# Two-layer graph network with attention, linear attention and routed experts

A Trainium2 kernel in raw Bass, and a series of changes to it. Each change is traced through the code, then its result is given.

The kernel keeps 1250 rows of 512 values as ten tiles of 125 partitions in `XR` and passes them through attention, graph, linear-attention and expert stages. Float32 operands are cut into a high and a low float32r part, and `mm3` multiplies them with three matmuls that accumulate in PSUM. Each engine has a `Queue` that records instructions with their semaphore waits and increments; a token is a semaphore and a count, and `Ring` objects hand out buffers and PSUM banks together with the tokens that must be awaited before reuse. The layer-0 attention runs over four pairs of heads: `weights_of` forms the exponentials of a unit, `apply_weights` multiplies them with the values two units later, and steps that prepare the next pair fill the gaps. `barrier` separates the phases.

## The inputs

The reference program's inputs, by name, type and shape:

~~~text
x: float32 [1250, 512]
src: int32 [40000]
dst: int32 [40000]
edge_attr_64: float32 [40000, 64]
L0_gnn_W_l: float32 [512, 512]
L0_gnn_b_l: float32 [512]
L0_gnn_W_r: float32 [512, 512]
L0_gnn_gamma: float32 [512]
L0_gnn_beta: float32 [512]
L0_mix_W_qk: float32 [1024, 512]
L0_ffn_attn_norm_w: float32 [512]
L0_ffn_wq: float32 [512, 512]
L0_ffn_wk: float32 [512, 512]
L0_ffn_wv: float32 [512, 512]
L0_ffn_wo: float32 [512, 512]
L0_ffn_ffn_norm_w: float32 [512]
L0_ffn_router_w: float32 [512, 8]
L0_ffn_w1: float32 [8, 512, 2048]
L0_ffn_w2: float32 [8, 2048, 512]
L1_gnn_u: float32 [1, 16]
L1_gnn_W1: float32 [576, 1024]
L1_gnn_b1: float32 [1024]
L1_gnn_W2: float32 [1024, 512]
L1_gnn_b2: float32 [512]
L1_mix_w_qkv: float32 [512, 1536]
L1_mix_proj_mat: float32 [8, 64, 64]
L1_mix_w_proj: float32 [512, 512]
L1_mix_b_proj: float32 [512]
L1_ffn_router_w: float32 [512, 8]
L1_ffn_w1: float32 [8, 512, 256]
L1_ffn_b1: float32 [8, 256]
L1_ffn_w2: float32 [8, 256, 512]
L1_ffn_b2: float32 [8, 512]
~~~

## The kernel

This version passes the check below. Parts that the changes do not touch are left out, as marked.

~~~python
from contextlib import ExitStack
import concourse.bass as bass
from concourse import mybir
F32 = mybir.dt.float32
FR = mybir.dt.float32r
BF = mybir.dt.bfloat16
F16 = mybir.dt.float16
I32 = mybir.dt.int32
U32 = mybir.dt.uint32
ALU = mybir.AluOpType
ACT = mybir.ActivationFunctionType
AX = mybir.AxisListType
N = 1250
D = 512
P = 125
NT = 10
NE = 40000
NST = 40
KT = 8
CH = [(0, 418), (418, 416), (834, 416)]
GROUPS = ((0, 384), (384, 128), (512, 384), (896, 384))
EXP_ROWS = 1280
CAP = 512
SLAB = 1024
NSTG = 3
NSPL = 3
BIG = float(2 ** 33)
C5 = [(0, 500), (500, 500), (1000, 250)]
class Queue:
    def __init__(self, sem):
        self.sem, self.chain = sem, False
        self.n = 0
        self.items = []
        self.stack = []
        self.seen = {}
        self.pending = []
        self.regs = {}
    def op(self, fn, after=(), inc=True, sem=None, dma=None):
        waits = list(after) + self.pending
        self.pending = []
# ... lines 41 to 59 left out
        return (self.sem, self.n)
    def last(self):
        if self.items and self.items[-1][0] == "op" and self.items[-1][3] is None:
            k, w, f, _, _ = self.items[-1]
            self.items[-1] = (k, w, f, self.sem, 1)
            self.n += 1
        return (self.sem, self.n)
    def load(self, names, flags):
        self.flush()
        self.items.append(("load", list(zip(names, flags))))
    def begin_if(self, flag, idle=None):
        self.flush()
        self.stack.append(((self.items, self.n, dict(self.seen), flag, idle), []))
        self.items = []
    def end_if(self):
        self.last()
        (outer, n0, seen, flag, idle), dmas = self.stack.pop()
        body = self.items
        skipped = {}
        for d in dmas:
            skipped[d] = skipped.get(d, 0) + 16
        skip = [(d.sem, d.n - k, k) for d, k in skipped.items()]
        if self.n > n0 and idle is None:
            skip.append((self.sem, n0, self.n - n0))
        self.items = outer
        self.items.append(("if", flag, body, skip, idle if self.n > n0 else None, self.n - n0))
        self.seen = seen
    def flush(self):
        if self.pending:
            todo = [(s, v) for s, v in self.pending if self.seen.get(s, 0) < v]
            for s, v in todo:
                self.seen[s] = max(v, self.seen.get(s, 0))
            self.pending = []
            self.items.append(("wait", todo))
    def emit(self, e, items=None):
        for it in self.items if items is None else items:
            if it[0] == "op":
                for s, v in it[1]:
                    e.wait_ge(s, v)
                ins = it[2](e)
                if it[3] is not None:
                    ins.then_inc(it[3], it[4])
            elif it[0] == "wait":
                for s, v in it[1]:
                    e.wait_ge(s, v)
            elif it[0] == "load":
                for name, flag in it[1]:
                    self.regs[name] = e.value_load(flag)
            else:
                _, flag, body, skip, idle, count = it
                r = self.regs[flag] if isinstance(flag, str) else e.value_load(flag)
                with e.If(r > 0):
                    self.emit(e, body)
                with e.Else():
                    if idle is not None:
                        idle(e).then_inc(self.sem, count)
                    for s, v, k in skip:
                        if v:
                            e.wait_ge(s, v)
                        e.sem_inc(s, k)
class Stream:
    def __init__(self, sem):
        self.sem, self.n = sem, 0
class Ring:
    def __init__(self, bufs):
        self.bufs, self.i = bufs, 0
        self.free = [[] for _ in bufs]
        self.held = [False for _ in bufs]
    def get(self):
        assert not all(self.held)
        while self.held[self.i % len(self.bufs)]:
            self.i += 1
        j = self.i % len(self.bufs)
        self.i += 1
        self.held[j] = True
        return j, self.bufs[j], self.free[j]
    def put(self, j, toks):
        self.free[j] = list(toks)
        self.held[j] = False
def build(nc, a, out):
    ctx = ExitStack()
    def sem(name):
        return ctx.enter_context(nc.semaphore(name))
# ... lines 143 to 148 left out
    streams = []
    def stream(name):
        s = Stream(sem(name))
        streams.append(s)
        return s
    def alloc(st, name, shape, dt):
        return st.enter_context(nc.sbuf_tensor(name, shape, dt))
    def mm(o, l, r, start, stop, after=(), inc=False, skip=False):
        return pe.op(lambda e: nc.tensor.matmul(o, l, r, start=start, stop=stop, skip_group_check=skip),
                     after, inc)
    def mm3(o, A, B, first, last, after=(), inc=False, skip=False):
        mm(o, A[0], B[0], first, False, after, skip=skip)
        mm(o, A[0], B[1], False, False, skip=skip)
        return mm(o, A[1], B[0], False, last, inc=inc, skip=skip)
    def mm2(o, A, b, first, last, after=(), inc=False, skip=False):
        mm(o, A[0], b, first, False, after, skip=skip)
        return mm(o, A[1], b, False, last, inc=inc, skip=skip)
    def transp(o, i, idn, after=(), inc=False):
        return pe.op(lambda e: nc.tensor.transpose(o, i, idn), after, inc)
    def tt(o, x, y, op, after=(), q=None):
        return (q or dve).op(lambda e: e.tensor_tensor(o, x, y, op), after)
    def ts(o, x, s1, s2, op0, op1=None, after=(), q=None):
        if op1 is None:
            return (q or dve).op(lambda e: e.tensor_scalar(o, x, s1, None, op0), after)
        return (q or dve).op(lambda e: e.tensor_scalar(o, x, s1, s2, op0, op1), after)
    def stt(o, x, s, y, op0, op1, after=()):
        return dve.op(lambda e: e.scalar_tensor_tensor(o, x, s, y, op0, op1), after)
    def copy(o, x, after=(), q=None):
        return (q or dve).op(lambda e: e.tensor_copy(o, x), after)
    def acopy(o, x, after=()):
        return act.op(lambda e: e.copy(o, x), after)
    def actv(o, x, func, after=(), bias=0.0, scale=1.0, accum=None):
        if accum is None:
            return act.op(lambda e: e.activation(o, x, func, bias=bias, scale=scale), after)
        return act.op(lambda e: e.activation(o, x, func, bias=bias, scale=scale, accum_out=accum), after)
    def memset(o, v, q=None, after=()):
        return (q or pool).op(lambda e: e.memset(o, v), after)
    def recip(o, x, after=()):
        return dve.op(lambda e: e.reciprocal(o, x), after)
    def reduce(o, x, op, after=(), negate=False):
        return dve.op(lambda e: e.tensor_reduce(o, x, AX.X, op, negate=negate), after)
    def dma(o, i, st, after=(), q=None):
        return (q or sp).op(lambda e: e.dma_start(o, i), after, dma=st)
    def rows125(o, i, st, after=()):
        dma(o[0:120], i[0:120], st, after)
        return dma(o[120:125], i[120:125], st, after)
    def split(hi, lo, src, after=(), q=None):
        t = acopy(hi, src, after)
        return tt(lo, src, hi.bitcast(F32), ALU.subtract, [t, *after], q=q)
    def barrier():
        toks = [q.last() for q in engines if q.n or q.items]
        toks = [t for t in toks if t[1]] + [(s.sem, s.n) for s in streams if s.n]
        for q in engines:
            q.pending = list(toks)
    def chained(on):
        for q in (act, dve, pool):
            if q.chain and not on and q.n:
                q.pending = q.pending + [(q.sem, q.n)]
            q.chain = on
    XR = alloc(ctx, "XR", [128, NT, D], F32)
    WST = alloc(ctx, "WST", [128, NSTG, SLAB], F32)
    WH = alloc(ctx, "WH", [128, NSPL, SLAB], FR)
    WL = alloc(ctx, "WL", [128, NSPL, SLAB], FR)
# ... lines 212 to 221 left out
    Xs = nc.dram_tensor("Xs", (8 * EXP_ROWS, D), F32, kind="Internal").ap()
    Ys = nc.dram_tensor("Ys", (8 * EXP_ROWS, D), F32, kind="Internal").ap()
    AG = nc.dram_tensor("AG", (N, 64), F32, kind="Internal").ap()
    X1 = nc.dram_tensor("X1", (N, D), F32, kind="Internal").ap()
    PS = ctx.enter_context(nc.psum_tensor("PS", [128, 8, 512], F32))
# ... lines 227 to 229 left out
    class Slab:
        def __init__(self, i, tok):
            self.i, self.k, self.tok = i, i % NSPL, [tok]
        def part(self, off, kt, n):
            return [(WH[:, self.k, off + t * n:off + (t + 1) * n], WL[:, self.k, off + t * n:off + (t + 1) * n])
                    for t in range(kt)]
    class Slabs:
        def __init__(self, pieces):
            self.pieces = pieces
            self.loaded = self.cut = self.used = 0
            self.dtok, self.ctok = {}, {}
            self.stage_free = [[] for _ in range(NSTG)]
            self.free = [[] for _ in range(NSPL)]
            self.busy = [False] * NSPL
        def load(self):
# ... lines 245 to 258 left out
            self.loaded += 1
        def split(self):
            i = self.cut
            while self.loaded <= i:
                self.load()
            j, k = i % NSTG, i % NSPL
            assert not self.busy[k]
            self.busy[k] = True
            t = split(WH[:, k, :], WL[:, k, :], WST[:, j, :], [self.dtok[i], *self.free[k]])
            self.stage_free[j] = [t]
            self.ctok[i] = t
            self.cut += 1
            while self.loaded < i + NSTG and self.loaded < len(self.pieces):
                self.load()
        def ahead(self):
            while self.cut < min(self.used + 1, len(self.pieces)) and not self.busy[self.cut % NSPL]:
                self.split()
        def next(self):
            i = self.used
            while self.cut <= i:
                self.split()
            self.used += 1
            self.ahead()
            return Slab(i, self.ctok[i])
        def done(self, s, toks):
            self.free[s.k] = list(toks)
            self.busy[s.k] = False
            self.ahead()
    w_st = [Stream(sem(f"d_w{j}")) for j in range(NSTG)]
    def rowtiles(w):
        return w.rearrange("(k p) n -> p k n", p=128)
    def expert_slabs(w1, w2, e, F):
        s = [[(0, rowtiles(w1[e][:, 256 * c:256 * (c + 1)]))] for c in range(F // 256)]
        return s + [[(0, rowtiles(w2[e][256 * c:256 * (c + 1), :]))] for c in range(F // 256)]
# ... lines 293 to 322 left out
    def tile_stats(i, after):
        return dve.op(lambda e: e.bn_stats(st6[0:P, i, :], XR[0:P, i, :]), after)
    def norm_stats(t):
        for i in range(NT):
            t = dve.op(lambda e, i=i: e.bn_aggr(mv[0:P, i, :], st6[0:P, i, :]), [t])
        t = actv(rstd[0:P, :], mv[0:P, :, 1], ACT.Sqrt, [t, t_zf], bias=eps[0:P, :])
        return recip(rstd[0:P, :], rstd[0:P, :], [t])
    def normed(o, i, after=()):
        return ts(o, XR[0:P, i, :], mv[0:P, i, 0:1], rstd[0:P, i:i + 1], ALU.subtract, ALU.mult, after)
    def to_fm(src, ring, after):
        j, b, w = ring.get()
        for c in range(4):
            t = transp(b[:, 128 * c:128 * c + P], src[:, 128 * c:128 * (c + 1)], ident[0:P, 0:P],
                       [*after, *w], inc=c == 3)
        return j, b.rearrange("p (c n) -> p c n", c=4)[:, :, 0:P], t
    def elu1(ps, n, hi, lo, tmp, after, parts=128):
        j, t3, w = tmp.get()
        x, y = t3[0:parts, 0, 0:n], t3[0:parts, 1, 0:n]
        t = ts(x, ps, 0.0, None, ALU.min, None, [*after, *w])
        t = actv(x, x, ACT.Exp, [t])
        t_ps = stt(y, ps, 0.0, x, ALU.max, ALU.add, [t])
        t = split(hi, lo, y, [t_ps, *after])
        tmp.put(j, [t])
        return t_ps, t
    def query(c5, Wq, X, wt, Q, free, tmp, ring):
        h = c5 % 2
        o = 2 * P * c5
# ... lines 350 to 357 left out
    def mcols(sA, sB):
        r = []
        for s in (sA, sB):
            W = s.part(0, 4, 256)
            for m in range(2):
                r.append([(x[:, 128 * m:128 * (m + 1)], y[:, 128 * m:128 * (m + 1)]) for x, y in W])
        return r
# ... lines 365 to 383 left out
    def find(b, t):
        f = flt[b % 2]
        t1 = ts(f[0:P, 0, :], dstf[0:P, :], float(P * b), None, ALU.is_ge, None, [t, *f_free[b % 2]])
        t2 = stt(f[0:P, 1, :], dstf[0:P, :], float(P * (b + 1)), f[0:P, 0, :], ALU.is_lt, ALU.mult, [t1])
        t = reduce(fl[0:P, b, :], v3(f[:, 1, :]), ALU.max, [t2])
        f_free[b % 2] = [t]
        return t
# ... lines 391 to 422 left out
    ZR = alloc(mx, "ZR", [128, 128], FR)
# ... lines 424 to 433 left out
    def kv_step(i, t_k):
        k2 = i % 2
        for c in range(4):
            cs = slice(128 * c, 128 * (c + 1))
            A = (kth[k2][0:P, cs], ktl[k2][0:P, cs])
            mm3(PS[:, c, :], A, (xnh[0:P, i, :], xnl[0:P, i, :]), i == 0, i == NT - 1, [t_k])
            t = mm2(PS[:, 4, 2 * c:2 * c + 2], A, onesR[0:P, :], False, i == NT - 1, inc=c == 3, skip=True)
        kt_free[k2] = [t]
        return t
# ... lines 443 to 479 left out
    for c5 in range(5):
# ... lines 481 to 483 left out
        for h in range(2):
# ... lines 485 to 487 left out
            for c in range(4):
                A = (qth[c5 % 2][:, c, P * h:P * (h + 1)], qtl[c5 % 2][:, c, P * h:P * (h + 1)])
                t = mm3(bk2[0:P, 0:2], A, (ksh[:, c, :], ksl[:, c, :]), c == 0, c == 3, [*w, *w2, t_now, t_kv],
                        inc=c == 3)
            for c in range(4):
                A = (qth[c5 % 2][:, c, P * h:P * (h + 1)], qtl[c5 % 2][:, c, P * h:P * (h + 1)])
# ... lines 494 to 524 left out
    ZB = alloc(ed, "ZB", [128, 512], BF)
    ZF = alloc(ed, "ZF", [128, D], F32)
# ... lines 527 to 563 left out
    AC = [(0, 512), (512, 512), (1024, 226)]
    def part(b, c):
        return PS[0:P, 3 * (b % 2) + c, :]
    def idle(q, b, x):
        if q is pe:
            return lambda e: nc.tensor.matmul(part(b, 0)[:, 0:2], ZB[0:P, 0:P], ZB[0:P, 0:2], start=False, stop=False,
                                              skip_group_check=True)
        if q is act:
            return lambda e: e.copy(scr[act][0:1, 45 * b + x:45 * b + x + 1], ZB[0:1, 0:1])
        if q in scr:
            return lambda e: e.memset(scr[q][0:1, 45 * b + x:45 * b + x + 1], 0.0)
        return None
    def soft_split(hi, lo, src, after, w):
        j, f, wf = pf.get()
        shape = src.shape
# ... lines 579 to 762 left out
    def row(v):
        return v.rearrange("(o n) -> o n", o=1).to_broadcast([128, v.shape[0]])
# ... lines 765 to 771 left out
    t_n = norm_stats(t_st)
    def inv_root(o, x, after, scale=1.0):
        t = actv(o, x, ACT.Sqrt, after, bias=eps[0:P, :], scale=scale)
        return recip(o, o, [t])
# ... lines 776 to 781 left out
    for i in range(NT + 2):
# ... lines 783 to 789 left out
        if i >= 2:
            j, src, t = stages[i - 2]
            rs = slice(P * (i - 2), P * (i - 1))
            ring.put(j, [split(aTh[:, :, rs], aTl[:, :, rs], src, [t])])
    copy(swp[:], csw[:], [t_ca])
    copy(identR[:], ident[:])
    copy(sel[:], cse[:, 2:4, :], [t_ca])
    copy(half[:], cse[:, 0:2, :], [t_ca])
    copy(masks[:], cmk[:], [t_ca])
    barrier()
    pre.close()
    qh = [alloc(ph, f"qh{i}", [128, N], FR) for i in range(2)]
    ql = [alloc(ph, f"ql{i}", [128, N], FR) for i in range(2)]
    kh = [alloc(ph, f"kh{i}", [128, N], FR) for i in range(2)]
    kl = [alloc(ph, f"kl{i}", [128, N], FR) for i in range(2)]
    mrow = alloc(ph, "mrow", [128, N], FR)
    vh = alloc(ph, "vh", [128, NT, 192], FR)
    vl = alloc(ph, "vl", [128, NT, 192], FR)
    oh = alloc(ph, "oh", [128, N], FR)
    ol = alloc(ph, "ol", [128, N], FR)
    E_r = Ring([alloc(ph, f"E{i}", [128, 504], F32) for i in range(4)])
    num = alloc(ph, "num", [128, 500], F32)
    den = alloc(ph, "den", [128, 500], F32)
    P_r = Ring([(alloc(ph, f"Ph{i}", [128, 504], FR), alloc(ph, f"Pl{i}", [128, 504], FR)) for i in range(3)])
    U_r = Ring([(alloc(ph, "uh", [128, 2 * P], FR), alloc(ph, "ul", [128, 2 * P], FR))])
    memset(mrow[:].bitcast(F32), 0.0, q=dve)
    memset(vh[:, :, 64:128].bitcast(F32), 1.0, q=dve)
    t_v1 = memset(vl[:, :, 64:128].bitcast(F32), 0.0, q=dve)
    ring = Ring(banks[0:5])
    acc = Ring(banks[5:8])
    set_free = [[], []]
    v_free, o_free, nd_free = [t_v1], [], []
    LAG = 3
    class Pair:
        def __init__(self, p):
            self.p, self.z = p, p % 2
            self.toks = []
            self.t_m, self.t_r = [None, None], [None, None]
            self.x1 = self.x2 = None
            self.step = 0
            self.vx = self.t_v = None
            self.t_o, self.acc = {}, {}
    STEPS = [(z, 2 * P * c) for c in range(5) for z in range(2)]
    def project_qk(w):
        n = 2 * P
        i = w.step
        w.step += 1
        x0 = x2 = None
        if i == 0:
            w.s1 = main_a.next()
        if i < len(STEPS):
            z, o = STEPS[i]
            Wz = w.s1.part(512 * z, 4, 128)
            j, bk, wt = ring.get()
            for k in range(4):
                t = mm3(bk[:, 0:n], Wz[k], (aTh[:, k, o:o + n], aTl[:, k, o:o + n]), k == 0, k == 3,
                        [*wt, *w.s1.tok], inc=k == 3)
            if i == len(STEPS) - 1:
                main_a.done(w.s1, [t])
        if w.x2 is not None:
            z2, o2, j4, r2, t3 = w.x2
            H, L = ((qh, ql), (kh, kl))[z2]
            cs = slice(o2, o2 + n)
            t3 = split(H[w.z][:, cs], L[w.z][:, cs], r2[:, 0:n], [t3, *set_free[w.z]])
            w.toks = [act.last(), t3]
            E_r.put(j4, [t3])
        if w.x1 is not None:
            z1, o1, ju, uh, ul, t_u, j3, r1, t1 = w.x1
            j2, bk2, w2 = ring.get()
            mm(bk2[:, 0:n], swp[:], uh[:], True, False, [*w2, t_u])
            t_s = mm(bk2[:, 0:n], swp[:], ul[:], False, True, inc=True)
            U_r.put(ju, [t_s])
            j4, r2, w4 = E_r.get()
            t2 = tt(r2[:, 0:n], bk2[:, 0:n], sinT[:, o1:o1 + n], ALU.mult, [t_s, *w4])
            ring.put(j2, [t2])
            t3 = tt(r2[:, 0:n], r1[:, 0:n], r2[:, 0:n], ALU.add, [t1, t2], q=pool)
            E_r.put(j3, [t3])
            x2 = (z1, o1, j4, r2, t3)
        if i < len(STEPS):
            ju, (uh, ul), wu = U_r.get()
            t_u = split(uh[:], ul[:], bk[:, 0:n], [t, *wu])
            j3, r1, w3 = E_r.get()
            t1 = tt(r1[:, 0:n], bk[:, 0:n], cosT[:, o:o + n], ALU.mult, [t_u, *w3])
            ring.put(j, [t1])
            x0 = (z, o, ju, uh, ul, t_u, j3, r1, t1)
        w.x1, w.x2 = x0, x2
    def project_v(w, i):
        n = 2 * P
        if i == 0:
            w.s2 = main_a.next()
        x0 = None
        if i < 5:
            Wv = w.s2.part(0, 4, 128)
            o = n * i
            j, bk, wt = acc.get()
            for k in range(4):
                t = mm3(bk[:, 0:n], Wv[k], (aTh[:, k, o:o + n], aTl[:, k, o:o + n]), k == 0, k == 3,
                        [*wt, *w.s2.tok], inc=k == 3)
            je, f, we = E_r.get()
            t2 = acopy(f[:, 0:n], bk[:, 0:n], [t, *we])
            acc.put(j, [t2])
            x0 = (i, je, f, t2)
        if w.vx is not None:
            i1, je, f, t2 = w.vx
            j, bk, wt = acc.get()
            for c in range(2):
                t = transp(bk[0:P, 128 * c:128 * (c + 1)], f[:, P * c:P * (c + 1)], ident[:], [*wt, t2], inc=c == 1)
            E_r.put(je, [t])
            src = bk[0:P, 0:256].rearrange("p (c a f) -> p c a f", a=2, f=64)
            dst = [x[0:P, 2 * i1:2 * i1 + 2, :].rearrange("p c (a f) -> p c a f", f=64)[:, :, 0::2, :]
                   for x in (vh, vl)]
            w.t_v = split(dst[0], dst[1], src, [t, *v_free])
            acc.put(j, [w.t_v])
        w.vx = x0
    def project_o(w, i):
        nonlocal o_free
        W = w.s2.part(512, 1, 512)[0]
        j, bk, wt = ring.get()
        t = mm3(bk[0:P, :], (oh[:, P * i:P * (i + 1)], ol[:, P * i:P * (i + 1)]), W, True, True,
                [*wt, w.t_o[i // 4]], inc=True)
        t2 = tt(XR[0:P, i, :], XR[0:P, i, :], bk[0:P, :], ALU.add, [t])
        ring.put(j, [t2])
        o_free = [t]
        if w.p == 3:
            j, bk, wt = ring.get()
            w.t_sq = actv(bk[0:P, :], XR[0:P, i, :], ACT.Square, [t2, *wt], accum=ssq[0:P, i:i + 1])
            ring.put(j, [w.t_sq])
        if i == NT - 1:
            main_a.done(w.s2, [t])
    def row_max(w, h, i, c):
# ... lines 920 to 928 left out
        if diag:
            z = i % 2
            d = P * i - z - o
            for x in range(2):
                t = mm(bk[0:P, d:d + P + 1], half[hs, x, 0:P], masks[hs, z, x, :], False, x == 1, inc=x == 1)
        w.t_m[h] = reduce(mxc[0:P, h, i, c:c + 1], bk[0:P, 0:n], ALU.max, [t])
        ring.put(j, [w.t_m[h]])
    def max_row(w, h):
        t = reduce(mneg[0:P, h, :], mxc[0:P, h, :, :], ALU.max, [w.t_m[h]], negate=True)
        r = 64 * h + 32 * w.z
        for (o, n) in C5:
            j, bk, wt = ring.get()
            for c in range(n // P):
                t2 = mm(bk[0:1, (P + 1) * c:(P + 1) * (c + 1)], mneg[0:P, h, o // P + c:o // P + c + 1],
                        identR[0:P, 0:P + 1], True, True, [*wt, t], inc=P * (c + 1) == n, skip=True)
            src = bk[0:1, 0:(P + 1) * (n // P)].rearrange("p (c n) -> p c n", n=P + 1)[:, :, 0:P]
            w.t_r[h] = acopy(mrow[r:r + 1, o:o + n].rearrange("p (c n) -> p c n", n=P), src,
                             [t2, t_v1, *set_free[w.z]])
            ring.put(j, [w.t_r[h]])
    CHUNKS = ([[0], [2], [1, 3]], [[0], [1], [2], [6], [3], [4], [5, 7]], [[kt, kt + 1] for kt in range(0, NT, 2)])
    UNITS = [(c, [(h, kt) for kt in kts]) for c, x in enumerate(CHUNKS) for h in range(2) for kts in x]
    LASTS = {}
    for c, parts in UNITS:
        for h, kt in parts:
            LASTS[c, h] = kt
    def weights_of(w, u):
        c, parts = u
        o, n = C5[c]
        j, bk, wt = ring.get()
        pieces = []
        x0 = 0
        for h, kt in parts:
            z = kt % 2
            q0 = max(o, P * kt - z)
            m = o + n - q0
            hs = slice(64 * h, 64 * h + 64)
            ks, qs = slice(P * kt, P * (kt + 1)), slice(q0, o + n)
            dst = bk[0:P, x0:x0 + m]
            mm(dst, kh[w.z][hs, ks], qh[w.z][hs, qs], True, False, [*wt, *w.toks, w.t_r[h]], skip=True)
            mm(dst, sel[hs, w.z, 0:P], mrow[hs, qs], False, False, skip=True)
            if P * kt >= o:
                for x in range(2):
                    mm(bk[0:P, x0:x0 + P + 1], half[hs, x, 0:P], masks[hs, 2 + z, x, :], False, False, skip=True)
            mm(dst, kh[w.z][hs, ks], ql[w.z][hs, qs], False, False, skip=True)
            t = mm(dst, kl[w.z][hs, ks], qh[w.z][hs, qs], False, True, inc=True, skip=True)
            pieces.append((h, kt, q0 - o, m, x0))
            x0 += m
        je, ex, we = E_r.get()
        jp, (hi, lo), wp = P_r.get()
        t_e = actv(ex[0:P, 0:x0], bk[0:P, 0:x0], ACT.Exp, [t, *we], scale=0.125)
        ring.put(j, [t_e])
        t_h = acopy(hi[0:P, 0:x0], ex[0:P, 0:x0], [t_e, *wp])
        t_l = tt(lo[0:P, 0:x0], ex[0:P, 0:x0], hi[0:P, 0:x0].bitcast(F32), ALU.subtract, [t_e, t_h, *wp])
        E_r.put(je, [t_l])
        return (c, pieces, jp, hi, lo, t_l)
    todo = []
    def apply_weights(w, x):
        nonlocal nd_free
        c, pieces, jp, hi, lo, t_l = x
        o, n = C5[c]
        done = []
        for h, kt, d, m, x0 in pieces:
            if kt == 0:
                w.acc[h] = acc.get()
            ja, bk, wt = w.acc[h]
            last = kt == LASTS[c, h]
            vs = slice(64 * h, 64 * h + 128)
            t = mm3(bk[:, d:d + m], (vh[0:P, kt, vs], vl[0:P, kt, vs]),
                    (hi[0:P, x0:x0 + m], lo[0:P, x0:x0 + m]), kt == 0, last, [*wt, t_l, w.t_v, t_v1], inc=True,
                    skip=True)
            if last:
                done.append(h)
        P_r.put(jp, [t])
        for h in done:
            ja, bk, wt = w.acc[h]
            rs, rd = slice(64 * h, 64 * h + 64), slice(64 - 64 * h, 128 - 64 * h)
            acopy(num[rs, 0:n], bk[rs, 0:n], [t, *nd_free])
            t2 = acopy(den[rs, 0:n], bk[rd, 0:n], [t, *nd_free])
            acc.put(ja, [t2])
        if 1 not in done:
            return
        def piece(x0):
            nonlocal nd_free
            cs = slice(x0, x0 + 2 * P)
            t3 = recip(den[:, cs], den[:, cs], [t2])
            t3 = tt(num[:, cs], num[:, cs], den[:, cs], ALU.mult, [t3])
            os = slice(o + x0, o + x0 + 2 * P)
            t3 = copy(oh[:, os], num[:, cs], [t3, *o_free])
            t3 = tt(ol[:, os], num[:, cs], oh[:, os].bitcast(F32), ALU.subtract, [t3])
            w.t_o[c] = t3
            nd_free = [t3]
        todo.extend(lambda x0=x0: piece(x0) for x0 in range(0, n, 2 * P))
        ready.append([3, range(4 * c, 4 * c + n // P)])
    ready = []
    def prepare(w):
        r = []
        for c in range(6):
            r += [(2.0, lambda: project_qk(w)) for _ in range(2)]
            if c:
                r += [(0.7, lambda h=h, i=i, x=x: row_max(w, h, i, x)) for i in (2 * c - 2, 2 * c - 1)
                      for h in range(2) for x in range((P * (i + 1) + 499) // 500)]
        return r
    cur = Pair(0)
    fill = prepare(cur)
    for i in range(6):
        for _ in range((len(fill) + 5 - i) // (6 - i)):
            fill.pop(0)[1]()
        project_v(cur, i)
    max_row(cur, 0)
    max_row(cur, 1)
    for p in range(4):
        nxt = Pair(p + 1) if p < 3 else None
        fill = prepare(nxt) if nxt else []
        share = sum(x for x, _ in fill) / (len(UNITS) - 1)
        due = 0.0
        outs = []
        flight = []
        for u in UNITS:
            flight.append(weights_of(cur, u))
            due += share
            while fill and due >= fill[0][0]:
                due -= fill[0][0]
                fill.pop(0)[1]()
            for x in ready:
                x[0] -= 1
            while ready and ready[0][0] <= 0:
# ... lines 1055 to 1057 left out
            if len(flight) >= LAG:
                apply_weights(cur, flight.pop(0))
                if todo:
                    todo.pop(0)()
        while flight:
            apply_weights(cur, flight.pop(0))
            if fill:
                fill.pop(0)[1]()
        t = pe.last()
        set_free[cur.z] = [t]
        v_free = [t]
        while todo:
            todo.pop(0)()
        while ready:
            outs += list(ready.pop(0)[1])
        if nxt is None:
            for i in outs:
                project_o(cur, i)
            t_sq = cur.t_sq
            break
        while fill:
            fill.pop(0)[1]()
        for i in range(6):
            if i == 3:
                max_row(nxt, 0)
            if i == 4:
                max_row(nxt, 1)
            for _ in range(2):
                if outs:
                    project_o(cur, outs.pop(0))
            project_v(nxt, i)
        assert not outs
        cur = nxt
    barrier()
    ph.close()
    def experts(tag, slabs, layer, t_stats, each):
        first = layer == 0
        F = 2048 if first else 256
        FT = F // 128
        rows = EXP_ROWS if first else CAP
        groups = GROUPS if first else GROUPS[0:2]
        w1, w2 = (a["L0_ffn_w1"], a["L0_ffn_w2"]) if first else (a["L1_ffn_w1"], a["L1_ffn_w2"])
        ph = ExitStack()
        sx = stream(f"d_{tag}x")
        ss = stream(f"d_{tag}s")
        rt = ExitStack()
        gwt = alloc(ph, tag + "gwt", [128, NT, 2], F32)
# ... lines 1105 to 1162 left out
        def col(k):
            return sm[0:P, k, :]
        def wide(x):
            return x.rearrange("p (t o) -> p t o", o=1).to_broadcast([P, NT, 8])
# ... lines 1167 to 1203 left out
        for k in range(2):
# ... lines 1205 to 1208 left out
            if not first:
                kp = col(10 + k)
                ts(kp, sl, float(CAP), None, ALU.is_lt)
                tt(gwt[0:P, :, k], gwt[0:P, :, k], kp, ALU.mult)
                tt(po, po, dump[:, :, k], ALU.subtract)
                tt(po, po, kp, ALU.mult)
                tt(po, po, dump[:, :, k], ALU.add)
            t_pos = copy(posi[0:P, :, k], po)
        chained(False)
        for g, (g0, _) in enumerate(groups):
            ts(cnt[0:1, :, g], PS[0:1, 1, 80:88], float(g0), None, ALU.is_gt, None, [t_rk])
        for i in range(NT):
            for k in range(2):
                pool.op(lambda e, i=i, k=k: e.indirect_dma_start(
                    Xs[:, :], bass.IndirectOffsetOnAxis(ap=posi[0:P, i, k:k + 1], axis=0),
                    un[0:P, i, :], None), [t_pos, t_u[-1], t_zero[0]], dma=ss)
        barrier()
        rt.close()
        wk = ExitStack()
        xg = [alloc(wk, f"{tag}xg{i}", [128, 3, D], F32) for i in range(2)]
        gh = [alloc(wk, f"{tag}gh{i}", [128, 4, 384], FR) for i in range(2)]
        gl = [alloc(wk, f"{tag}gl{i}", [128, 4, 384], FR) for i in range(2)]
        hh = alloc(wk, tag + "hh", [128, FT, 384], FR)
        hl = alloc(wk, tag + "hl", [128, FT, 384], FR)
        ht = Ring([alloc(wk, f"{tag}ht{i}", [128, 384], F32) for i in range(3)])
        yo = [alloc(wk, f"{tag}yo{i}", [128, 3, D], F32) for i in range(2)]
        s_xg = [stream(f"d_{tag}xg{i}") for i in range(2)]
        s_yo = [stream(f"d_{tag}yo{i}") for i in range(2)]
        if not first:
            b1t = vec[:, 20:36].rearrange("p (e c) -> p e c", c=2)
            b2t = alloc(wk, tag + "b2", [128, 2, D], F32)
            s_b2 = [stream(f"d_b2{i}") for i in range(2)]
        st = {"n": 0, "xg": [[], []], "g": [[], []], "h": [], "yo": [[], []], "b2": [[], []]}
        ring = Ring(banks)
        if first:
            x1r = alloc(wk, tag + "x1", [128, NT, D], F32)
            t_xr = rows125(x1r[0:P], x1v, stream(f"d_{tag}xr"))
            for i in range(NT):
                tt(XR[0:P, i, :], XR[0:P, i, :], x1r[0:P, i, :], ALU.add, [t_xr], q=pool)
        def fetch(e, g):
            n = st["n"]
            st["n"] += 1
            k2 = n % 2
            r0, size = rows * e + groups[g][0], groups[g][1]
            nt = size // 128
            t = dma(xg[k2][:, 0:nt, :], Xs[r0:r0 + size, :].rearrange("(t p) d -> p t d", p=128), s_xg[k2],
                    st["xg"][k2])
            return n, k2, nt, r0, t
        def turn(f):
            n, k2, nt, r0, t_l = f
            for ti in range(nt):
                j, bk, w = ring.get()
                for c in range(4):
                    t = transp(bk[:, 128 * c:128 * (c + 1)], xg[k2][:, ti, 128 * c:128 * (c + 1)], ident[:],
                               [*w, t_l], inc=c == 3)
                src = bk[:, :].rearrange("p (c n) -> p c n", c=4)
                t2 = split(gh[k2][:, :, 128 * ti:128 * (ti + 1)], gl[k2][:, :, 128 * ti:128 * (ti + 1)], src,
# ... lines 1266 to 1268 left out
            return t2
        def run(e, f, t_g, sl, nxt=None):
            n, k2, nt, r0, _ = f
            gs = 128 * nt
# ... lines 1273 to 1425 left out
    for h in range(2):
# ... lines 1427 to 1449 left out
        for i in range(NT):
            j, bk, w = ring.get()
            for k in range(4):
                t = mm3(bk[0:P, :], (h1h[:, k, P * i:P * (i + 1)], h1l[:, k, P * i:P * (i + 1)]), W2[k], k == 0,
                        k == 3, [*w, *sA.tok, *sB.tok, t3], inc=k == 3)
            t2 = tt(XR[0:P, i, :], XR[0:P, i, :], bk[0:P, :], ALU.add, [t, t_y[i]])
            ring.put(j, [t2])
        h_free = [t]
        main_b.done(sA, [t])
        main_b.done(sB, [t])
    barrier()
    g1.close()
    mx = ExitStack()
    bdF = alloc(mx, "bdF", [128, 4, 128], F32)
    bdh = alloc(mx, "bdh", [128, 4, 128], FR)
    bdl = alloc(mx, "bdl", [128, 4, 128], FR)
    bmk = alloc(mx, "bmk", [128, 128], F32)
    wqh = alloc(mx, "wqh", [128, 4, D], FR)
    wql = alloc(mx, "wql", [128, 4, D], FR)
    kvF = alloc(mx, "kvF", [128, 4, 128], F32)
    kvh = alloc(mx, "kvh1", [128, 4, 128], FR)
    kvl = alloc(mx, "kvl1", [128, 4, 128], FR)
    ksF = alloc(mx, "ksF", [128, 4, 2], F32)
    ksh = alloc(mx, "ksh1", [128, 4, 2], FR)
    ksl = alloc(mx, "ksl1", [128, 4, 2], FR)
    tmp = Ring([alloc(mx, f"em{i}", [128, 2, D], F32) for i in range(2)])
    kst = ExitStack()
    wkh = alloc(kst, "wkh", [128, 4, D], FR)
    wkl = alloc(kst, "wkl", [128, 4, D], FR)
    kth = [alloc(kst, f"kth1{i}", [128, D], FR) for i in range(2)]
    ktl = [alloc(kst, f"ktl1{i}", [128, D], FR) for i in range(2)]
    vh = [alloc(kst, f"vh1{i}", [128, 4, 130], FR) for i in range(2)]
    vl = [alloc(kst, f"vl1{i}", [128, 4, 130], FR) for i in range(2)]
    s_m = stream("d_m")
    t = memset(bdF[:], 0.0)
    for i in range(2):
        memset(vh[i][:, :, 128:130].bitcast(F32), 1.0)
        t_v1 = memset(vl[i][:, :, 128:130].bitcast(F32), 0.0)
    for p in range(4):
        for z in range(2):
            dma(bdF[64 * z:64 * z + 64, p, 64 * z:64 * z + 64], a["L1_mix_proj_mat"][2 * p + z], s_m, [t])
    t_bd = dma(bmk[:], a["c_bmask"], s_m)
    t_bd = split(bdh[:], bdl[:], bdF[:], [t_bd])
    ring = Ring(banks[4:8])
    def fold(H, L):
        for half in range(2):
            s = main_b.next()
            W = s.part(0, 2, 512)
# ... lines 1498 to 1514 left out
    kt_free = [[t_v1], [t_v1]]
    def kv1_step(i, toks):
        k2 = i % 2
        for p in range(4):
            cs = slice(128 * p, 128 * (p + 1))
            t = mm3(PS[:, p, 0:130], (kth[k2][0:P, cs], ktl[k2][0:P, cs]), (vh[k2][0:P, p, :], vl[k2][0:P, p, :]),
                    i == 0, i == NT - 1, toks, inc=p == 3)
        kt_free[k2] = [t]
        return t
    prev = None
    for i in range(NT):
        k2 = i % 2
        A = [(yTh[:, k, P * i:P * (i + 1)], yTl[:, k, P * i:P * (i + 1)]) for k in range(4)]
        j, bk, w = ring.get()
        for k in range(4):
            t = mm3(bk[0:P, :], A[k], (wkh[:, k, :], wkl[:, k, :]), k == 0, k == 3, [*w, t_wk], inc=k == 3)
        t_ps, t_k = elu1(bk[0:P, :], D, kth[k2][0:P, :], ktl[k2][0:P, :], tmp, [t, *kt_free[k2]], P)
        ring.put(j, [t_ps])
        j, bk, w = ring.get()
        for k in range(4):
            t = mm3(bk[0:P, :], A[k], Wv[k], k == 0, k == 3, [*w, *wtok], inc=k == 3)
        if prev is not None:
            kv1_step(*prev)
        t_v = split(vh[k2][0:P, :, 0:128], vl[k2][0:P, :, 0:128], bk[0:P, :].rearrange("p (c n) -> p c n", c=4),
                    [t, *kt_free[k2]])
        ring.put(j, [t_v])
        prev = (i, [t_k, t_v])
    t = kv1_step(*prev)
    main_b.done(sA, [t])
    main_b.done(sB, [t])
    for p in range(4):
        tt(kvF[:, p, :], PS[:, p, 0:128], bmk[:], ALU.mult, [t])
        t_k = tt(ksF[:, p, :], PS[:, p, 128:130], bmk[:, 0:128:64], ALU.mult, [t])
    split(kvh[:], kvl[:], kvF[:], [t_k])
    t_kv = split(ksh[:], ksl[:], ksF[:], [t_k])
    last = t
    kst.close()
    qth = [alloc(mx, f"qth1{i}", [128, 4, 2 * P], FR) for i in range(2)]
    qtl = [alloc(mx, f"qtl1{i}", [128, 4, 2 * P], FR) for i in range(2)]
    oT = Ring([(alloc(mx, f"oth{i}", [128, 4, P + 1], FR), alloc(mx, f"otl{i}", [128, 4, P + 1], FR))
               for i in range(2)])
    o_r = Ring([alloc(mx, f"on{i}", [128, D], F32) for i in range(2)])
    zr = alloc(mx, "zr1", [128, NT, 8], F32)
    q_free = [[t_kv, last], [t_kv, last]]
    ring2 = Ring(banks[4:8] + banks[0:4])
    ring2.free = ring.free + [[t_kv] for _ in range(4)]
    ring = ring2
    sA, sB = main_b.next(), main_b.next()
    Wo = sA.part(0, 2, 512) + sB.part(0, 2, 512)
    wtok = sA.tok + sB.tok
    Wq = [[(wqh[:, k, 128 * m:128 * (m + 1)], wql[:, k, 128 * m:128 * (m + 1)]) for k in range(4)] for m in range(4)]
    Qa = ((yTh, yTl), [t_wq], (qth, qtl), q_free, tmp, ring)
    def mixed(i, toks):
        h, c2 = i % 2, (i // 2) % 2
        j, bk, w = ring.get()
        j2, bk2, w2 = ring.get()
        for c in range(4):
            A = (qth[c2][:, c, P * h:P * (h + 1)], qtl[c2][:, c, P * h:P * (h + 1)])
            mm3(bk[0:P, 128 * c:128 * (c + 1)], A, (kvh[:, c, :], kvl[:, c, :]), True, True, [*w, *w2, *toks])
            t = mm3(bk2[0:P, 2 * c:2 * c + 2], A, (ksh[:, c, :], ksl[:, c, :]), True, True, inc=c == 3)
        t2 = recip(zr[0:P, i, :], bk2[0:P, 0:8], [t])
        ring.put(j2, [t2])
        jo, on, wo_ = o_r.get()
        t3 = tt(on[0:P, :].rearrange("p (h f) -> p h f", h=8), bk[0:P, :].rearrange("p (h f) -> p h f", h=8),
                zr[0:P, i, :].rearrange("p (h o) -> p h o", o=1).to_broadcast([P, 8, 64]), ALU.mult, [t2, *wo_])
        ring.put(j, [t3])
        return t, jo, on, t3
    def out1(x, i):
        _, jo, on, t3 = x
        j, src, t = to_fm(on[0:P, :], ring, [t3])
        o_r.put(jo, [t])
        jt, (th, tl), wt = oT.get()
        t2 = split(th[:, :, 0:P], tl[:, :, 0:P], src, [t, *wt])
        ring.put(j, [t2])
        return jt, th, tl, t2
    def out2(x, i):
        jt, th, tl, t2 = x
        j, bk, w = ring.get()
        for c in range(4):
            t = mm3(bk[0:P, :], (th[:, c, 0:P], tl[:, c, 0:P]), Wo[c], c == 0, c == 3, [*w, t2, *wtok], inc=c == 3)
        oT.put(jt, [t])
        t = tt(XR[0:P, i, :], XR[0:P, i, :], bk[0:P, :], ALU.add, [t])
        ring.put(j, [t])
        return tile_stats(i, [t])
# ... lines 1599 to 1625 left out
    def _(e):
        sp.emit(e)
    @block.scalar
    def _(e):
        act.emit(e)
    @block.vector
    def _(e):
        dve.emit(e)
    @block.gpsimd
    def _(e):
        pool.emit(e)
    @block.tensor
    def _(e):
        pe.emit(e)
    ctx.close()
def constants():
# ... lines 1642 to 1672 left out
    return {
        "c_ident": np.eye(128, dtype=f),
        "c_swap": np.eye(128, dtype=f)[r ^ 1],
        "c_iota": np.tile(np.arange(N, dtype=np.float16), (128, 1)),
# ... lines 1677 to 1683 left out
_INS = ["x", "src", "dst", "edge_attr_64", "L0_ffn_wq", "L0_ffn_wk", "L0_ffn_wv", "L0_ffn_wo", "L0_ffn_router_w",
# ... lines 1685 to 1687 left out
_VECTORS = ["L0_gnn_b_l", "L0_gnn_gamma", "L0_gnn_beta", "L1_gnn_b1", "L1_ffn_b1"]
_TRANSPOSED = {"WlT": "L0_gnn_W_l", "WrT": "L0_gnn_W_r", "WqkT": "L0_mix_W_qk", "WqkvT": "L1_mix_w_qkv"}
def kernel(**inputs):
# ... lines 1691 to 1703 left out
    aps = {n: nc.dram_tensor("in_" + n, v.shape, _mybir.dt.from_np(v.dtype), kind="ExternalInput").ap()
           for n, v in arrays.items()}
    out = nc.dram_tensor("out_x", (N, D), F32, kind="ExternalOutput").ap()
# ... lines 1707 to 1710 left out
~~~

## The check

Each version is built for the chip and then run in the instruction-level simulator with its race detector on. The run must end, and the outputs must be finite and agree with the reference within bounds. A version can fail by a data race (a PSUM bank conflict among them), a semaphore race, a deadlock, NaN or inf, wrong values, a read of memory that it has not written, or a refusal by the build. The simulator fills memory that was never written with NaN and refuses most reads of bytes that still belong to an earlier tile.

## Change 1, to the kernel above

~~~diff
--- before.py
+++ after.py
@@ -807,16 +807,16 @@
     vl = alloc(ph, "vl", [128, NT, 192], FR)
     oh = alloc(ph, "oh", [128, N], FR)
     ol = alloc(ph, "ol", [128, N], FR)
-    E_r = Ring([alloc(ph, f"E{i}", [128, 504], F32) for i in range(4)])
+    E_r = Ring([alloc(ph, f"E{i}", [128, 500], F32) for i in range(4)])
     num = alloc(ph, "num", [128, 500], F32)
     den = alloc(ph, "den", [128, 500], F32)
-    P_r = Ring([(alloc(ph, f"Ph{i}", [128, 504], FR), alloc(ph, f"Pl{i}", [128, 504], FR)) for i in range(3)])
+    P_r = Ring([(alloc(ph, f"Ph{i}", [128, 500], FR), alloc(ph, f"Pl{i}", [128, 500], FR)) for i in range(3)])
     U_r = Ring([(alloc(ph, "uh", [128, 2 * P], FR), alloc(ph, "ul", [128, 2 * P], FR))])
     memset(mrow[:].bitcast(F32), 0.0, q=dve)
     memset(vh[:, :, 64:128].bitcast(F32), 1.0, q=dve)
     t_v1 = memset(vl[:, :, 64:128].bitcast(F32), 0.0, q=dve)
-    ring = Ring(banks[0:5])
-    acc = Ring(banks[5:8])
+    ring = Ring(banks[0:6])
+    acc = Ring(banks[6:8])
     set_free = [[], []]
     v_free, o_free, nd_free = [t_v1], [], []
     LAG = 3
@@ -828,7 +828,7 @@
             self.x1 = self.x2 = None
             self.step = 0
             self.vx = self.t_v = None
-            self.t_o, self.acc = {}, {}
+            self.t_o = {}
     STEPS = [(z, 2 * P * c) for c in range(5) for z in range(2)]
     def project_qk(w):
         n = 2 * P
@@ -945,67 +945,51 @@
             w.t_r[h] = acopy(mrow[r:r + 1, o:o + n].rearrange("p (c n) -> p c n", n=P), src,
                              [t2, t_v1, *set_free[w.z]])
             ring.put(j, [w.t_r[h]])
-    CHUNKS = ([[0], [2], [1, 3]], [[0], [1], [2], [6], [3], [4], [5, 7]], [[kt, kt + 1] for kt in range(0, NT, 2)])
-    UNITS = [(c, [(h, kt) for kt in kts]) for c, x in enumerate(CHUNKS) for h in range(2) for kts in x]
-    LASTS = {}
-    for c, parts in UNITS:
-        for h, kt in parts:
-            LASTS[c, h] = kt
     def weights_of(w, u):
-        c, parts = u
+        c, h, kt = u
         o, n = C5[c]
+        z = kt % 2
+        q0 = max(o, P * kt - z)
+        m = o + n - q0
+        hs = slice(64 * h, 64 * h + 64)
         j, bk, wt = ring.get()
-        pieces = []
-        x0 = 0
-        for h, kt in parts:
-            z = kt % 2
-            q0 = max(o, P * kt - z)
-            m = o + n - q0
-            hs = slice(64 * h, 64 * h + 64)
-            ks, qs = slice(P * kt, P * (kt + 1)), slice(q0, o + n)
-            dst = bk[0:P, x0:x0 + m]
-            mm(dst, kh[w.z][hs, ks], qh[w.z][hs, qs], True, False, [*wt, *w.toks, w.t_r[h]], skip=True)
-            mm(dst, sel[hs, w.z, 0:P], mrow[hs, qs], False, False, skip=True)
-            if P * kt >= o:
-                for x in range(2):
-                    mm(bk[0:P, x0:x0 + P + 1], half[hs, x, 0:P], masks[hs, 2 + z, x, :], False, False, skip=True)
-            mm(dst, kh[w.z][hs, ks], ql[w.z][hs, qs], False, False, skip=True)
-            t = mm(dst, kl[w.z][hs, ks], qh[w.z][hs, qs], False, True, inc=True, skip=True)
-            pieces.append((h, kt, q0 - o, m, x0))
-            x0 += m
+        ks, qs = slice(P * kt, P * (kt + 1)), slice(q0, o + n)
+        mm(bk[0:P, 0:m], kh[w.z][hs, ks], qh[w.z][hs, qs], True, False, [*wt, *w.toks, w.t_r[h]], skip=True)
+        mm(bk[0:P, 0:m], sel[hs, w.z, 0:P], mrow[hs, qs], False, False, skip=True)
+        if P * kt >= o:
+            for x in range(2):
+                mm(bk[0:P, 0:P + 1], half[hs, x, 0:P], masks[hs, 2 + z, x, :], False, False, skip=True)
+        mm(bk[0:P, 0:m], kh[w.z][hs, ks], ql[w.z][hs, qs], False, False, skip=True)
+        t = mm(bk[0:P, 0:m], kl[w.z][hs, ks], qh[w.z][hs, qs], False, True, inc=True, skip=True)
         je, ex, we = E_r.get()
         jp, (hi, lo), wp = P_r.get()
-        t_e = actv(ex[0:P, 0:x0], bk[0:P, 0:x0], ACT.Exp, [t, *we], scale=0.125)
+        t_e = actv(ex[0:P, 0:m], bk[0:P, 0:m], ACT.Exp, [t, *we], scale=0.125)
         ring.put(j, [t_e])
-        t_h = acopy(hi[0:P, 0:x0], ex[0:P, 0:x0], [t_e, *wp])
-        t_l = tt(lo[0:P, 0:x0], ex[0:P, 0:x0], hi[0:P, 0:x0].bitcast(F32), ALU.subtract, [t_e, t_h, *wp])
+        t_h = acopy(hi[0:P, 0:m], ex[0:P, 0:m], [t_e, *wp])
+        t_l = tt(lo[0:P, 0:m], ex[0:P, 0:m], hi[0:P, 0:m].bitcast(F32), ALU.subtract, [t_e, t_h, *wp],
+                 q=pool if kt % 4 == 3 else dve)
         E_r.put(je, [t_l])
-        return (c, pieces, jp, hi, lo, t_l)
+        return (u, q0 - o, m, jp, hi, lo, t_l)
     todo = []
     def apply_weights(w, x):
-        nonlocal nd_free
-        c, pieces, jp, hi, lo, t_l = x
+        u, d, m, jp, hi, lo, t_l = x
+        c, h, kt = u
         o, n = C5[c]
-        done = []
-        for h, kt, d, m, x0 in pieces:
-            if kt == 0:
-                w.acc[h] = acc.get()
-            ja, bk, wt = w.acc[h]
-            last = kt == LASTS[c, h]
-            vs = slice(64 * h, 64 * h + 128)
-            t = mm3(bk[:, d:d + m], (vh[0:P, kt, vs], vl[0:P, kt, vs]),
-                    (hi[0:P, x0:x0 + m], lo[0:P, x0:x0 + m]), kt == 0, last, [*wt, t_l, w.t_v, t_v1], inc=True,
-                    skip=True)
-            if last:
-                done.append(h)
+        if kt == 0:
+            w.acc = acc.get()
+        ja, bk, wt = w.acc
+        last = kt == (o + n) // P - 1
+        vs = slice(64 * h, 64 * h + 128)
+        t = mm3(bk[:, d:d + m], (vh[0:P, kt, vs], vl[0:P, kt, vs]), (hi[0:P, 0:m], lo[0:P, 0:m]), kt == 0, last,
+                [*wt, t_l, w.t_v, t_v1], inc=True, skip=True)
         P_r.put(jp, [t])
-        for h in done:
-            ja, bk, wt = w.acc[h]
-            rs, rd = slice(64 * h, 64 * h + 64), slice(64 - 64 * h, 128 - 64 * h)
-            acopy(num[rs, 0:n], bk[rs, 0:n], [t, *nd_free])
-            t2 = acopy(den[rs, 0:n], bk[rd, 0:n], [t, *nd_free])
-            acc.put(ja, [t2])
-        if 1 not in done:
+        if not last:
+            return
+        rs, rd = slice(64 * h, 64 * h + 64), slice(64 - 64 * h, 128 - 64 * h)
+        acopy(num[rs, 0:n], bk[rs, 0:n], [t, *nd_free])
+        t2 = acopy(den[rs, 0:n], bk[rd, 0:n], [t, *nd_free])
+        acc.put(ja, [t2])
+        if h == 0:
             return
         def piece(x0):
             nonlocal nd_free
@@ -1018,7 +1002,8 @@
             w.t_o[c] = t3
             nd_free = [t3]
         todo.extend(lambda x0=x0: piece(x0) for x0 in range(0, n, 2 * P))
-        ready.append([3, range(4 * c, 4 * c + n // P)])
+        ready.append([4, range(4 * c, 4 * c + n // P)])
+    UNITS = [(c, h, kt) for c, (o, n) in enumerate(C5) for h in range(2) for kt in range((o + n) // P)]
     ready = []
     def prepare(w):
         r = []
@@ -1031,9 +1016,9 @@
     cur = Pair(0)
     fill = prepare(cur)
     for i in range(6):
+        project_v(cur, i)
         for _ in range((len(fill) + 5 - i) // (6 - i)):
             fill.pop(0)[1]()
-        project_v(cur, i)
     max_row(cur, 0)
     max_row(cur, 1)
     for p in range(4):
~~~

Attention runs one key tile per unit, with six `ring` and two `acc` banks, 500-column buffers, some subtractions on `pool`, and `project_v` ahead of the fill steps in the first loop. Two things are to be checked: whether `main_a.next()` still gives `w.s1` and `w.s2` their own slabs, and whether `acc.get()` always finds one of two banks not held.

`Slabs.next` hands out pieces in list order. `project_qk` takes `w.s1` at its step 0, and `project_v` takes `w.s2` at `i == 0`. In the version it starts from, the first loop pops eight of 48 fill steps before `project_v(cur, 0)`, and the first of them is `project_qk`. Pairs 1 to 3 still take `w.s1` first, since their fill steps run among the units. Pair 0 now takes `w.s2` first, so it holds the query and key slab, and `w.s1` holds the value and output slab.

Both slabs are split whole over 1024 columns, so `w.s1.part(512 * z, 4, 128)` and `w.s2.part(512, 1, 512)` are legal reads of the wrong weights.

Units now run by chunk, head and key tile, so `w.acc` holds one bank from `kt == 0` to `last`. `project_v` holds one bank at a time and runs outside the unit loop, so two banks suffice. What breaks is the slab order: pair 0's `project_o` adds wrong numbers to `XR`.

Verdict: it gives wrong values.

Result: the version gave wrong values.

~~~text
output 0 (1250, 512): relative error 1.451e+00 (under 2e-2 is asked for); farthest at (146, 183): 48.0866584777832 for 3.74873423576355
~~~

## Change 2, to the kernel above

~~~diff
--- before.py
+++ after.py
@@ -989,22 +989,23 @@
         done = []
         for h, kt, d, m, x0 in pieces:
             if kt == 0:
-                w.acc[h] = acc.get()
-            ja, bk, wt = w.acc[h]
+                w.acc[h] = (*w.acc[0][0:3], n) if c == 2 and h else (*acc.get(), 0)
+            ja, bk, wt, y = w.acc[h]
             last = kt == LASTS[c, h]
             vs = slice(64 * h, 64 * h + 128)
-            t = mm3(bk[:, d:d + m], (vh[0:P, kt, vs], vl[0:P, kt, vs]),
+            t = mm3(bk[:, y + d:y + d + m], (vh[0:P, kt, vs], vl[0:P, kt, vs]),
                     (hi[0:P, x0:x0 + m], lo[0:P, x0:x0 + m]), kt == 0, last, [*wt, t_l, w.t_v, t_v1], inc=True,
                     skip=True)
             if last:
                 done.append(h)
         P_r.put(jp, [t])
         for h in done:
-            ja, bk, wt = w.acc[h]
+            ja, bk, wt, y = w.acc[h]
             rs, rd = slice(64 * h, 64 * h + 64), slice(64 - 64 * h, 128 - 64 * h)
-            acopy(num[rs, 0:n], bk[rs, 0:n], [t, *nd_free])
-            t2 = acopy(den[rs, 0:n], bk[rd, 0:n], [t, *nd_free])
-            acc.put(ja, [t2])
+            acopy(num[rs, 0:n], bk[rs, y:y + n], [t, *nd_free])
+            t2 = acopy(den[rs, 0:n], bk[rd, y:y + n], [t, *nd_free])
+            if c < 2 or h:
+                acc.put(ja, [t2])
         if 1 not in done:
             return
         def piece(x0):
~~~

In the last chunk, head 1 accumulates in head 0's `acc` bank at column offset `n`, and the bank is released only after head 1's copies. Two things are to be checked: whether head 1's matmuls are ordered against the `acopy` reads of head 0's columns in that bank, and whether head 0's accumulation has ended before head 1's `kt == 0` start.

In the last chunk `UNITS` gives head 0 five units and then head 1 five. When head 0's last unit is applied, two `acopy` calls on ACT read columns 0–249 of its bank, partitions 0–63 for `num` and 64–127 for `den`. The first token is not kept. `t2` is dropped too, because `if c < 2 or h:` is false and the function returns at `if 1 not in done:`.

Head 1's first matmul then writes columns 250–499 of that bank on 128 partitions, waiting for `[*wt, t_l, w.t_v, t_v1]`. `wt` freed the bank before head 0 began. With `LAG = 3`, head 1's `t_l` was recorded one iteration before the copies. Nothing in the list covers them. The Trainium skill's page "PSUM — Partial Sum Buffer" says that two engines collide on one bank and quadrant even at disjoint columns.

Head 0's accumulation did end with `kt` 9, and matmuls complete in program order, so head 1's start clears only bits. That place holds; the copies' reads race with the PE write.

Verdict: it fails with a data race.

Result: the version failed with a data race.

~~~text
PsumBankConflict: PSUM bank conflict (core 0): PE WRITE(PS) and the earlier Activation READ(PS) both use PSUM bank 7, partitions 0-31, and nothing orders them: the earlier instruction is Activation instruction #593 and engine PE is only synchronized with Activation instructions through #592. Two engines may not access one 2048-byte PSUM bank within the same 32-partition quadrant at the same time, reads included and whether or not their bytes overlap (here partitions 0-63 on Activation and 0-127 on PE): the bank is one single-ported RAM per partition and the hardware does not arbitrate. On trn2 the NEFF runs to completion and NRT reports TRAINIUM_NC_ERROR_TYPE_PSUM_COLLISION (NRT_EXEC_COMPLETED_WITH_ERR, code 1004), a colliding read can return corrupted data and a colliding Activation or DVE write is mostly dropped; measured for every pairing of a PE write, an Activation read or write and a DVE read or write in one block, clean across quadrants and across banks. Order the two with a semaphore wait, or put them on different banks. (neuron-cc's scheduler fences such pairs, in a pass concourse does not run; Tile serializes the accesses to each PSUM bank.)
[cut]
~~~

## Change 3, to the kernel above

~~~diff
--- before.py
+++ after.py
@@ -1075,18 +1075,19 @@
                 project_o(cur, i)
             t_sq = cur.t_sq
             break
-        while fill:
-            fill.pop(0)[1]()
-        for i in range(6):
-            if i == 3:
+        n = len(fill)
+        for i in range(NT):
+            while len(fill) * NT > n * (NT - 1 - i):
+                fill.pop(0)[1]()
+            if i == 4:
                 max_row(nxt, 0)
-            if i == 4:
-                max_row(nxt, 1)
-            for _ in range(2):
-                if outs:
+            if outs and i >= 2:
+                project_o(cur, outs.pop(0))
+            if i == 0:
+                while len(outs) > 8:
                     project_o(cur, outs.pop(0))
             project_v(nxt, i)
-        assert not outs
+        max_row(nxt, 1)
         cur = nxt
     barrier()
     ph.close()
~~~

The hand-over between pairs becomes a ten-step loop that spreads leftover `fill` steps, `project_o` and `project_v`, with `max_row(nxt, 0)` at step 4 and `max_row(nxt, 1)` after the loop. Two things are to be checked: whether all of head 0's `row_max` steps have run before `max_row(nxt, 0)` reads `mxc`, and whether `outs` is empty at the end so that `main_a.done` releases `w.s2`.

`prepare` builds 12 `project_qk` steps of 2.0 and 36 `row_max` steps of 0.7, in all 49.2. There are 6 + 14 + 10 = 30 units, and each adds `share`, 49.2 / 29, to `due`. After 30 units 50.9 has been granted, more than the whole list costs, so every step has been popped inside the unit loop. Hence `n` is 0 at the hand-over, its `while` never runs, and all `row_max` steps of both heads are recorded before `max_row(nxt, 0)` at step 4. `max_row(nxt, 1)` stands before `cur = nxt`, so `w.t_r[1]` exists when `weights_of` needs it.

At `i == 0` `outs` would be cut to at most eight entries, and steps 2 to 9 pop up to eight, so it ends empty. Tile 9 is last in it, and its `project_o` calls `main_a.done(w.s2, [t])`. Before that, `project_v(nxt, 0)` takes a slab three places after `cur.s1`, which `project_qk` has released, so the split's assertion holds. For `i` above 5, `project_v` has `w.vx` empty and does nothing.

Verdict: it passes the check.

Result: the version passed the check.
